# A change to a kernel

A Trainium2 kernel in raw Bass. Each change is traced through the code before it is run; then its result is given, and at the end why.

## The inputs

From the reference program:

~~~python
kernel_name = 'mk_rec_standalone_d1_rec_r8_3a41ec'
~~~

The reference program's inputs, by name, type and shape:

~~~text
r_x: float32 [512, 32, 128]
r_noise: float32 [512, 32, 8]
L0_rec_ln1_w: float32 [128]
L0_rec_ln1_b: float32 [128]
L0_rec_ln2_w: float32 [128]
L0_rec_ln2_b: float32 [128]
L0_rec_Wq: float32 [4, 128, 32]
L0_rec_Wk: float32 [4, 128, 32]
L0_rec_Wv: float32 [4, 128, 32]
L0_rec_Wo: float32 [128, 128]
L0_rec_bo: float32 [128]
L0_rec_Wr: float32 [128, 8]
L0_rec_br: float32 [8]
L0_rec_Wn: float32 [128, 8]
L0_rec_bn: float32 [8]
L0_rec_Wsk: float32 [128, 1]
L0_rec_bsk: float32 [1]
L0_rec_W1: float32 [8, 128, 512]
L0_rec_b1: float32 [8, 512]
L0_rec_W2: float32 [8, 512, 128]
L0_rec_b2: float32 [8, 128]
~~~

## The kernel

This version passes the check below. Parts that the changes do not touch are left out, as marked.

~~~python
from contextlib import ExitStack
import concourse.bass as bass
from concourse import mybir
ALU = mybir.AluOpType
ACT = mybir.ActivationFunctionType
AX = mybir.AxisListType
F32 = mybir.dt.float32
F32R = mybir.dt.float32r
BF16 = mybir.dt.bfloat16
U32 = mybir.dt.uint32
P = 128
EPS = 1e-5
NEG = -1e30
def wait(eng, sem, value):
    if not (isinstance(value, int) and value <= 0):
        eng.wait_ge(sem, value)
def build(nc, x, noise, ln1_w, ln1_b, ln2_w, ln2_b, Wq, Wk, Wv, Wo, bo, Wr, br, Wn, bn, Wsk, bsk,
          W1, b1, W2, b2, out):
    B, T, C = x.shape
    H, _, HS = Wq.shape
    E, _, HF = W1.shape
    K = 2
    N = B * T
    J = 4
    G = J * P
# ... lines 26 to 29 left out
    ER = N + G
    RW = 132
    LW = 96
    NL = 2 * E + 1
    FAR = 1 << 24
# ... lines 35 to 42 left out
    results_t = results.rearrange("(k n p) c -> p k n c", k=K, p=P)
# ... lines 44 to 46 left out
    with ctx:
        def sb(name, shape, dt=F32):
            return ctx.enter_context(nc.sbuf_tensor(name, shape, dt))
        def sem(name):
            return ctx.enter_context(nc.semaphore(name))
        ident = sb("ident", [P, P])
        before = sb("before", [P, P], BF16)
        ones = sb("ones", [P, P], BF16)
        zeros = sb("zeros", [P, P])
# ... lines 56 to 69 stand in the diff
        xres = sb("xres", [P, N // P, C])
        noise_sb = sb("noise_sb", [P, N // P, E])
        gates = sb("gates", [P, N // P, K])
        keep = sb("keep", [P, N // P])
        gdiff = sb("gdiff", [P, N // P])
        gexp = sb("gexp", [P, N // P])
# ... lines 76 to 82 stand in the diff
        log_var = sb("log_var", [P, 2, J])
        rstd0 = sb("rstd0", [P, 2, J])
        newt_a = sb("newt_a", [P, 2, J])
# ... lines 86 to 88 left out
        z1 = sb("z1", [P, 2, J, C])
        z2 = sb("z2", [P, 2, J, C])
        hT = sb("hT", [C, G])
# ... lines 92 to 98 stand in the diff
        psum_row = sb("psum_row", [P, H, J])
        prec = sb("prec", [P, H, J])
        pn = sb("pn", [P, H, J, T])
# ... lines 102 to 108 stand in the diff
        spl = sb("spl", [P, J, E])
        nsp = sb("nsp", [P, J, E])
        noisy = sb("noisy", [P, J, E])
# ... lines 112 to 123 stand in the diff
        blocks_of = sb("blocks_of", [P, E])
        over = sb("over", [P, E, NG])
        steps512 = sb("steps512", [P, NG])
        below = sb("below", [P, E, E])
# ... lines 128 to 140 left out
        fill_u = sb("fill_u", [P, E], U32)
        region_no = sb("region_no", [P, E])
        count = sb("count", [P, E])
# ... lines 144 to 157 left out
        yT = sb("yT", [C, G])
        yin = [hhi[:, 0:K], hhi[:, K:2 * K], hlo[:, 0:K], hlo[:, K:2 * K]]
        yin = [y.rearrange("p k (j c) -> p k j c", c=C).bitcast(F32) for y in yin]
# ... lines 161 to 164 left out
        ps = ctx.enter_context(nc.psum_tensor("ps", [P, 8, 512], F32))
        s_x_in0 = sem("x_in0")
        s_x_in1 = sem("x_in1")
        s_consts_in = sem("consts_in")
        s_biases_in = sem("biases_in")
        s_ident_set = sem("ident_set")
# ... lines 171 to 176 stand in the diff
        s_raw_in = sem("raw_in")
        s_cut_high = sem("cut_high")
        s_cut_low = sem("cut_low")
# ... lines 180 to 184 left out
        s_pay_zeroed = sem("pay_zeroed")
# ... lines 186 to 188 left out
        s_z1 = sem("z1_made")
# ... lines 190 to 193 left out
        s_q_copied = sem("q_copied")
        s_k_made = sem("k_made")
        s_k_copied = sem("k_copied")
# ... lines 197 to 203 stand in the diff
        s_p_sum = sem("p_sum")
        s_p_inv = sem("p_inv")
        s_p_norm = sem("p_norm")
        s_pT_made = sem("pT_made")
        s_o_made = sem("o_made")
# ... lines 209 to 219 stand in the diff
        s_token_next = sem("token_next")
        s_pay_made = sem("pay_made")
        s_word_made = sem("word_made")
        s_sent0 = sem("sent0")
        s_sent1 = sem("sent1")
        s_table = sem("table")
        s_fill_u = sem("fill_u")
# ... lines 227 to 269 left out
        w1_in, w2_in = [s_w1_in0, s_w1_in1, s_w1_in2, s_w1_in3], [s_w2_in0, s_w2_in1, s_w2_in2, s_w2_in3]
        e_in = [s_e_in0, s_e_in1, s_e_in2, s_e_in3]
        res_out = [s_res_out0, s_res_out1, s_res_out2, s_res_out3]
# ... lines 273 to 279 stand in the diff
        pay_u = pay[:].bitcast(U32)
        blank_u = blank[:].bitcast(U32)
# ... lines 282 to 289 left out
        def blocks(eng, body):
            eng.wait_ge(s_table, TABLE)
# ... lines 292 to 299 left out
        def tiles(a, n):
            return a[:, bass.ds(n * J, J), :]
# ... lines 302 to 311 left out
        def apart(eng, *waits):
            known = [(q, v if isinstance(v, int) else eng.to_reg(v)) for q, v in waits]
            if not all(isinstance(v, int) for _, v in known):
                eng.wait_ge(s_pool_consts, 1)
            for q, v in known:
                wait(eng, q, v)
        def live(n):
            return not isinstance(n, int) or 0 <= n < NG
# ... lines 320 to 324 left out
        def upto(n):
            return min(n, NG) if isinstance(n, int) else n
        block = ctx.enter_context(nc.Block())
        @block.sync
        def _(sp):
            def load_x(n, par):
                apart(sp, (s_z1, n - 1))
                sp.dma_start(tiles(xres, n), xt[:, bass.ds(n * J, J), :]).then_inc(x_in[par], 16)
            def zero_results(n):
                sp.dma_start(results[bass.ds(n * K * G, K * G), :].rearrange("(p r) c -> p r c", p=P),
                             zeros[:].unsqueeze(1).to_broadcast([P, K * J, C])).then_inc(s_results_zeroed, 16)
            load_x(0, 0)
            load_x(1, 1)
            sp.dma_start(norm1[:, 0:1], ln1_w.unsqueeze(1)).then_inc(s_consts_in, 16)
            sp.dma_start(norm1[:, 1:2], ln1_b.unsqueeze(1)).then_inc(s_consts_in, 16)
            sp.dma_start(norm2[:, 0:1], ln2_w.unsqueeze(1)).then_inc(s_consts_in, 16)
            sp.dma_start(norm2[:, 1:2], ln2_b.unsqueeze(1)).then_inc(s_consts_in, 16)
# ... lines 342 to 344 left out
            sp.dma_start(wo[:], Wo).then_inc(s_consts_in, 16)
            sp.wait_ge(s_router_zeroed, 1)
# ... lines 347 to 356 stand in the diff
                load_x(n, 0)
                zero_results(n)
# ... lines 359 to 362 left out
            with nc.allow_non_contiguous_dma(reason="a few KB of biases"):
                for e in range(E):
                    sp.dma_start(bias_t[:, e, 0:CH], b1[e].rearrange("(k p) -> p k", p=P)).then_inc(s_biases_in, 16)
                    sp.dma_start(bias_t[:, e, CH:CH + 1], b2[e].unsqueeze(1)).then_inc(s_biases_in, 16)
            sp.wait_ge(s_biases_in, 16 * (4 + 2 * E))
            with nc.allow_non_contiguous_dma(reason="a few KB of biases"):
# ... lines 369 to 376 left out
            sp.wait_ge(s_fill_u, 1)
# ... lines 378 to 384 left out
            sp.wait_ge(s_table, TABLE)
# ... lines 386 to 388 left out
            def load_block(i, slot):
# ... lines 390 to 396 left out
                sp.dma_start(w1x[:, slot].bitcast(F32), wsplit1[bass.ds(at, P), :]).then_inc(w1_in[slot], 16)
                sp.dma_start(w2x[:, slot].bitcast(F32), wsplit2[bass.ds(at, P), :]).then_inc(w2_in[slot], 16)
# ... lines 399 to 401 left out
            def load_results(n, slot):
                apart(sp, (s_f_made, n - 3))
                for k in range(K):
                    sp.dma_start(yin[slot][:, k], results_t[:, k, bass.ds(n * J, J), :]).then_inc(f_in[slot], 16)
# ... lines 406 to 411 left out
        def _(pe):
            def transposes(to, of, ready):
                for j in range(J):
                    m = nc.tensor.transpose(to[:, j * P:(j + 1) * P], of[:, j], ident[:])
                m.then_inc(ready, 1)
            def keep_clock(times):
                for _ in range(times):
                    nc.tensor.matmul(ps[:, 0, 2 * P:4 * P], ones[:], filler[:], start=True, stop=True)
            def step(t, par):
                odd = 1 - par
                n = t
# ... lines 423 to 437 stand in the diff
                if live(n):
                    pe.wait_ge(s_z1, n + 1)
                    wait(pe, s_x1_made, n - 2)
                    transposes(ps[:, 4, :], z1[:, odd], s_z1T_made)
                n = t + 1
                if live(n):
                    pe.wait_ge(s_hT_made, n + 1)
                    nc.tensor.matmul(ps[:, 4, :], wq[:].rearrange("c h s -> c (h s)"), hT[:],
                                     start=True, stop=True).then_inc(s_q_made, 1)
                    wait(pe, s_nT_made, n - 3)
                    nc.tensor.matmul(ps[:, 6, :], wk[:].rearrange("c h s -> c (h s)"), hT[:],
                                     start=True, stop=True).then_inc(s_k_made, 1)
# ... lines 450 to 456 stand in the diff
                                m = nc.tensor.matmul(ps[h * HS:(h + 1) * HS, b, P + j * T:P + (j + 1) * T],
                                                     v_sb[b * T:(b + 1) * T, odd, j, h * HS:(h + 1) * HS],
                                                     pT[b * T:(b + 1) * T, odd, h, j, :], start=True, stop=True,
                                                     tile_position=(b * T, h * HS))
# ... lines 461 to 475 stand in the diff
                if live(n):
                    pe.wait_ge(s_z2, n + 1)
                    wait(pe, s_k_copied, upto(n + 4))
                    transposes(ps[:, 6, :], z2[:, par], s_z2T_made)
                n = t + 1
                if live(n):
                    wait(pe, s_v_copied, n)
                    for j in range(J):
                        m = nc.tensor.matmul(ps[:, 5, j * P:(j + 1) * P], hT[:, j * P:(j + 1) * P],
                                             wv[:].rearrange("c h s -> c (h s)"), start=True, stop=True)
                    m.then_inc(s_v_made, 1)
                n = t - 1
# ... lines 488 to 507 stand in the diff
                wait(pe, s_x32_made, i)
                transposes(ps[:, 5, :], xg[slot][:, :, 0:C], s_xgT_made)
            def rows_out(i):
                wait(pe, s_yT_made, i + 1)
                wait(pe, s_yrow_copied, i)
                transposes(ps[:, 6, :], yT[:].rearrange("c (j p) -> c j p", j=J), s_yrow_made)
            def first_layer(i, slot, c):
# ... lines 515 to 520 left out
                wait(pe, s_h_hi, (i - 1) * CH + c + 1)
                nc.tensor.matmul(ps[:, c, :], w_hi, xhi[:, par], start=True, stop=False)
                nc.tensor.matmul(ps[:, c, :], w_hi, xlo[:, par], start=False, stop=False)
                nc.tensor.matmul(ps[:, c, :], w_lo, xhi[:, par], start=False, stop=True).then_inc(s_h_made, 1)
            def second_layer(i, slot, c):
                w_hi = w2x[:, slot, c * P:(c + 1) * P]
                w_lo = w2x[:, slot, HF + c * P:HF + (c + 1) * P]
                if c == 0:
                    pe.wait_ge(w2_in[slot], quad(i, slot, 16) + 16)
                    wait(pe, s_yT_made, i - 1)
# ... lines 531 to 534 left out
                nc.tensor.matmul(ps[:, bank, :], w_hi, hlo[:, c], start=False, stop=(c == CH - 1)).then_inc(s_y_part, 1)
# ... lines 536 to 544 left out
            pe.wait_ge(s_route, NG * ROUTE)
# ... lines 546 to 555 left out
        def _(act):
# ... lines 557 to 566 left out
            def step(t, par):
                odd = 1 - par
# ... lines 569 to 575 left out
                which = slice(0 if live(t + 2) else 1, 2 if live(t - 2) else 1)
                if live(t + 2) or live(t - 2):
                    act.wait_ge(s_norm, (t + 2) * NORM + 3)
                    nc.scalar.activation(log_var[:, which], var_eps[:, which], ACT.Ln).then_inc(s_norm_log, 1)
                    act.wait_ge(s_norm_log, t + 3)
# ... lines 581 to 587 stand in the diff
                n = t + 1
                if live(n):
                    act.wait_ge(s_z1T_made, n + 1)
                    wait(act, s_v_made, n)
                    nc.scalar.activation(hT[:], ps[:, 4, :], ACT.Identity, bias=norm1[:, 1:2],
                                         scale=norm1[:, 0:1]).then_inc(s_hT_made, 1)
                n = t - 2
                if live(n):
                    act.wait_ge(s_norm, (t + 3) * NORM)
                    wait(act, s_z2T_made, n - 1)
                    norm_rows(z2[:, par], 1, n).then_inc(s_z2, 1)
                n = t + 2
                if live(n):
                    act.wait_ge(s_norm, (t + 3) * NORM)
                    wait(act, s_z1T_made, n - 1)
                    norm_rows(z1[:, par], 0, n).then_inc(s_z1, 1)
                n = t + 1
                if live(n):
                    act.wait_ge(s_q_made, n + 1)
                    wait(act, s_s_made, n)
                    nc.scalar.activation(qT[:], ps[:, 4, :], ACT.Copy).then_inc(s_q_copied, 1)
                    act.wait_ge(s_k_made, n + 1)
                    nc.scalar.activation(kT[:], ps[:, 6, :], ACT.Copy).then_inc(s_k_copied, 1)
                n = t
                if live(n):
                    act.wait_ge(s_s_less, n + 1)
                    wait(act, s_p_norm, n)
                    nc.scalar.activation(probs[:], sc_m[:], ACT.Exp, scale=SCALE).then_inc(s_exp_made, 1)
                n = t - 1
                if live(n):
                    act.wait_ge(s_o_made, n + 1)
                    wait(act, s_wo_made, n)
# ... lines 620 to 622 left out
                if live(n):
                    act.wait_ge(s_z2T_made, n + 1)
                    wait(act, s_logits_made, n)
# ... lines 626 to 628 left out
                if live(n):
                    act.wait_ge(s_v_made, n + 1)
                    wait(act, s_o_made, n - 1)
# ... lines 632 to 634 left out
                if live(n):
                    wait(act, sent[par], pair(n, par, SENT))
                    nc.scalar.activation(pay[:, par, :, :, 0:C], z2[:, par].unsqueeze(1).to_broadcast([P, K, J, C]),
                                         ACT.Copy).then_inc(s_pay_made, 1)
                e = splits(t)
                if e is not None:
                    act.wait_ge(s_raw_in, 32 * (e + 1))
                    wait(act, s_cut_out, 32 * e)
                    nc.scalar.activation(wcut[:, :, 0:HF], raw, ACT.Copy).then_inc(s_cut_high, 1)
            load_raw(0)
            nc.scalar.preload_act_table_set("natural_log_exp_and_others")
            act.wait_ge(s_consts_in, CONSTS)
            act.wait_ge(s_pool_consts, 1)
            pipeline(nc.scalar, step)
            act.wait_ge(s_route, NG * ROUTE)
            nc.scalar.activation(gexp[:], gdiff[:], ACT.Exp).then_inc(s_gate_exp, 1)
            def affine_rows(i):
                act.wait_ge(s_xgT_made, i + 1)
                wait(act, s_x_lo, i)
                nc.scalar.activation(x32[:], ps[:, 5, :], ACT.Identity, bias=norm2[:, 1:2],
                                     scale=norm2[:, 0:1]).then_inc(s_x32_made, 1)
            def experts(i, slot):
                for c in range(CH):
                    act.wait_ge(s_h_made, i * CH + c + 1)
                    wait(act, s_h_lo, i * CH + c - 1)
                    b1_c = w1x[:, slot, 2 * HF + c:2 * HF + c + 1].bitcast(F32)
                    nc.scalar.activation(h32[:, c % 2], ps[:, c, :], ACT.Relu, bias=b1_c).then_inc(s_h32_made, 1)
                    wait(act, s_y_part, (i - 1) * CH + c + 1)
                    nc.scalar.activation(hhi[:, c], ps[:, c, :], ACT.Relu, bias=b1_c).then_inc(s_h_hi, 1)
# ... lines 664 to 667 left out
            def store(n, par):
                act.wait_ge(s_f_made, n + 1)
                act.dma_start(out_t[:, bass.ds(n * J, J), :], fin[:, par]).then_inc(f_out[par], 16)
# ... lines 671 to 676 left out
        def _(dve):
            ev = nc.vector
            def step(t, par):
                odd = 1 - par
                norms = [(w, n) for w, n in ((1, t - 2), (0, t + 2)) if live(n)]
                which = slice(0 if live(t + 2) else 1, 2 if live(t - 2) else 1)
                base = (t + 2) * NORM
# ... lines 684 to 690 stand in the diff
                    if live(t + 2):
                        apart(dve, (x_in[par], pair(t + 2, par, 16) + 16))
                        wait(dve, s_z1, t + 2)
                    for w, n in norms[::-1]:
                        if w == 1:
                            apart(dve, (s_x1_made, n + 1))
                            wait(dve, s_z2, n)
                        for j in range(J):
                            m = ev.bn_stats(stats[:, w, j:j + 1], tile(xres, n, j))
                    m.then_inc(s_norm, 1)
                    apart(dve, (s_norm, base + 1))
                    for w, n in norms:
                        for j in range(J):
                            m = ev.bn_aggr(moments[:, w, j], stats[:, w, j])
                    m.then_inc(s_norm, 1)
# ... lines 706 to 723 stand in the diff
                    dve.wait_ge(s_norm, base + 4)
                    ev.scalar_tensor_tensor(newt_b[:, which], newt_a[:, which], -0.5, var_eps[:, which], ALU.mult,
                                            ALU.mult).then_inc(s_norm, 1)
                    dve.wait_ge(s_norm, base + 5)
                    ev.scalar_tensor_tensor(rstd[:, which], newt_b[:, which], 1.5, rstd0[:, which], ALU.add,
                                            ALU.mult).then_inc(s_norm, 1)
                    dve.wait_ge(s_norm, base + 6)
                    ev.scalar_tensor_tensor(shift[:, which], moments[:, which, :, 0], -1.0, rstd[:, which], ALU.mult,
                                            ALU.mult).then_inc(s_norm, 1)
# ... lines 733 to 806 stand in the diff
                    wait(dve, s_o_made, n - 1)
                    ev.transpose(pT[:, par].rearrange("p h j t -> p (h j t)"),
                                 pn[:].rearrange("p h j t -> p (h j t)")).then_inc(s_pT_made, 1)
                e = splits(t)
                if e is not None:
                    dve.wait_ge(s_cut_high, e + 1)
                    ev.tensor_tensor(wcut[:, :, HF:2 * HF], wraw[:].rearrange("p (w f) -> p w f", w=2),
                                     wcut[:, :, 0:HF].bitcast(F32), ALU.subtract).then_inc(s_cut_low, 1)
# ... lines 815 to 825 stand in the diff
            dve.wait_ge(s_table, 2)
            ev.tensor_reduce(blocks_of[:], over[:], AX.X, ALU.add).then_inc(s_table, 1)
            dve.wait_ge(s_table, 3)
            ev.tensor_tensor(ends3[:], below[:], blocks_of[:].unsqueeze(1).to_broadcast([P, E, E]),
                             ALU.mult).then_inc(s_table, 1)
            dve.wait_ge(s_table, 4)
            ev.tensor_reduce(ends[:], ends3[:], AX.X, ALU.add).then_inc(s_table, 1)
            ev.tensor_scalar(jump[:], blocks_of[:], float(-G), float(ER), ALU.mult, ALU.add).then_inc(s_table, 1)
            dve.wait_ge(s_table, 6)
            ev.tensor_tensor(past[:], ends[:].unsqueeze(1).to_broadcast([P, MG + 1, E]),
                             block_no[:].unsqueeze(2).to_broadcast([P, MG + 1, E]), ALU.is_le).then_inc(s_table, 1)
            dve.wait_ge(s_table, 7)
            ev.tensor_tensor(past_jump[:], past[:], jump[:].unsqueeze(1).to_broadcast([P, MG + 1, E]),
                             ALU.mult).then_inc(s_table, 1)
            ev.tensor_reduce(exp_f[:], past[:], AX.X, ALU.add).then_inc(s_table, 1)
            dve.wait_ge(s_table, 9)
            ev.tensor_reduce(row_part[:], past_jump[:], AX.X, ALU.add).then_inc(s_table, 1)
            ev.tensor_scalar(weights_at[:], exp_f[:], float(E - 1), float(P), ALU.min, ALU.mult).then_inc(s_table, 1)
            dve.wait_ge(s_table, 11)
            ev.scalar_tensor_tensor(rows_at[:], block_no[:], float(G), row_part[:], ALU.mult,
                                    ALU.add).then_inc(s_table, 1)
            ev.tensor_tensor(fours_used[:], fours[:], ends[:, E - 1:E].to_broadcast([P, MG // 4]),
                             ALU.is_lt).then_inc(s_table, 1)
            dve.wait_ge(s_table, 13)
            ev.tensor_reduce(fours_sum[:], fours_used[:], AX.X, ALU.add).then_inc(s_table, 1)
            dve.wait_ge(s_table, 14)
            ev.tensor_scalar(fours_sum[:], fours_sum[:], 1.0, 4.0, ALU.max, ALU.mult).then_inc(s_table, 1)
            dve.wait_ge(s_table, 15)
            ev.tensor_scalar(blocks_more[:], fours_sum[:], -4.0, None, ALU.add).then_inc(s_table, 1)
            dve.wait_ge(s_gate_exp, 1)
            ev.tensor_scalar(gden[:], gexp[:], 1.0, None, ALU.add).then_inc(s_gate, 1)
# ... lines 857 to 859 left out
            ev.tensor_tensor(gates[:, :, 0], gfirst[:], keep[:], ALU.mult).then_inc(s_gate, 1)
            ev.tensor_tensor(gsecond[:], gexp[:], gfirst[:], ALU.mult).then_inc(s_gate, 1)
            dve.wait_ge(s_gate, 4)
            ev.tensor_tensor(gates[:, :, 1], gsecond[:], keep[:], ALU.mult).then_inc(s_gate, 1)
            dve.wait_ge(s_gate, 5)
            def split_rows(i, par):
                dve.wait_ge(s_x32_made, i + 1)
                wait(dve, s_h_made, (i - 1) * CH)
                ev.tensor_copy(xhi[:, par], x32[:]).then_inc(s_x_hi, 1)
                dve.wait_ge(s_x_hi, i + 1)
                ev.tensor_tensor(xlo[:, par], x32[:], xhi[:, par].bitcast(F32), ALU.subtract).then_inc(s_x_lo, 1)
            def copy_yT(i, slot):
                dve.wait_ge(s_y_part, (i + 1) * CH)
                wait(dve, s_yrow_made, i)
                ev.tensor_scalar(yT[:], ps[:, Y_BANKS[slot % 2], :], w2x[:, slot, 2 * HF:2 * HF + 1].bitcast(F32), None,
                                 ALU.add).then_inc(s_yT_made, 1)
            def copy_rows(i, slot):
                dve.wait_ge(s_yrow_made, i + 1)
                wait(dve, res_out[slot], quad(i, slot, 16 * J))
                ev.tensor_copy(yrow[slot].rearrange("p j c -> p (j c)"), ps[:, 6, :]).then_inc(s_yrow_copied, 1)
            def keep_words(i, slot):
                dve.wait_ge(e_in[slot], quad(i, slot, 16) + 16)
                wait(dve, res_out[slot], quad(i, slot, 16 * J))
                ev.tensor_copy(words[:, slot], xg[slot][:, :, C].bitcast(U32)).then_inc(s_words_kept, 1)
            def experts(i, slot):
                par = slot % 2
                for c in range(CH):
# ... lines 887 to 889 left out
                    wait(dve, s_y_part, (i - 1) * CH + c + 1)
                    ev.tensor_tensor(hlo[:, c], h32[:, c % 2], hhi[:, c].bitcast(F32), ALU.subtract).then_inc(s_h_lo, 1)
# ... lines 892 to 902 left out
            def combine(n, slot):
                par = slot % 2
                dve.wait_ge(f_in[slot], quad(n, slot, 16 * K) + 16 * K)
# ... lines 906 to 910 left out
                wait(dve, f_out[par], pair(n, par, 16))
                for j in range(J):
                    m = ev.scalar_tensor_tensor(fin[:, par, j:j + 1], yin[slot][:, 1, j:j + 1],
                                                tile(gates, n, j)[:, 0, 1:2], half[:, par, j:j + 1], ALU.mult, ALU.add)
# ... lines 915 to 919 left out
                    combine(n + d, d)
        @block.gpsimd
# ... lines 922 to 927 stand in the diff
            g.memset(below[:], 1.0).then_inc(s_mask_set, 1)
            g.memset(ones[:], 1.0)
# ... lines 930 to 937 stand in the diff
            g.iota(block_no[:], [[1, MG + 1]], base=0, channel_multiplier=0, allow_small_or_imprecise_dtypes=True)
            pool.wait_ge(s_ident_set, 1)
            g.affine_select(ident[:], ident[:], pattern=[[-1, P]], compare_op=ALU.not_equal, fill=1.0, base=0,
                            channel_multiplier=1)
            pool.wait_ge(s_mask_set, 3)
            g.affine_select(in_batch[:], in_batch[:], pattern=[[-T, NB], [-1, T]], compare_op=ALU.is_ge, fill=NEG,
                            base=0, channel_multiplier=1).then_inc(s_batch_mask, 1)
            pool.wait_ge(s_batch_mask, 1)
            g.affine_select(in_batch[:], in_batch[:], pattern=[[-T, NB], [0, T]], compare_op=ALU.is_ge, fill=0.0,
                            base=0, channel_multiplier=1)
            g.affine_select(before[:], before[:], pattern=[[1, P]], compare_op=ALU.is_gt, fill=0.0, base=0,
                            channel_multiplier=-1)
            g.affine_select(below[:], below[:], pattern=[[1, E], [-1, E]], compare_op=ALU.is_ge, fill=0.0, base=0,
                            channel_multiplier=0).then_inc(s_pool_consts, 1)
            g.iota(token[:], [[N, K], [P, J]], base=0, channel_multiplier=1,
                   allow_small_or_imprecise_dtypes=True).then_inc(s_token_next, 1)
            g.memset(pay[:], 0.0).then_inc(s_pay_zeroed, 1)
            g.memset(blank[:], 0.0).then_inc(s_blank_set, 1)
            pool.wait_ge(s_blank_set, 1)
# ... lines 957 to 973 stand in the diff
                                (s_token_next, n + 1))
# ... lines 975 to 981 stand in the diff
                            g.indirect_dma_start(rows, bass.IndirectOffsetOnAxis(
                                ap=rows_of[:, odd, k * J + j:k * J + j + 1], axis=0),
# ... lines 984 to 990 stand in the diff
                for j in range(J):
                    g.indirect_dma_start(results, bass.IndirectOffsetOnAxis(
                        ap=words[:, slot, j:j + 1], axis=0),
                        yrow[slot][:, j, :], None, bounds_check=K * N - 1,
# ... lines 995 to 1020 left out
~~~

## The check

Each version is built for the chip and then run in the instruction-level simulator with its race detector on. The run must end, and the outputs must be finite and agree with the reference within bounds. A version can fail by a data race, a semaphore race, a deadlock, NaN or inf, wrong values, a read of memory that it has not written, or a refusal by the build. The simulator fills memory that was never written with NaN and refuses most reads of bytes that still belong to an earlier tile.

## Change 1, to the kernel above

~~~diff
--- before.py
+++ after.py
@@ -56,14 +56,18 @@
         filler = sb("filler", [P, 2 * P], BF16)
         causal = sb("causal", [P, T])
         in_batch = sb("in_batch", [P, NB, T])
-        expert_no = sb("expert_no", [P, E])
+        expert_no = sb("expert_no", [P, E + 1])
+        ident16 = sb("ident16", [P, P], BF16)
+        mask16 = sb("mask16", [P, J, T], BF16)
+        bias_f = sb("bias_f", [P, LW + C])
+        bias_r = sb("bias_r", [P, LW + C])
+        bias_h = sb("bias_h", [P, LW + C], BF16)
+        bias3 = sb("bias3", [P, LW + C], BF16)
         wq = sb("wq", [C, H, HS])
         wk = sb("wk", [C, H, HS])
         wv = sb("wv", [C, H, HS])
         wo = sb("wo", [C, C])
         wrouter = sb("wrouter", [C, LW])
-        brouter = sb("brouter", [P, NL])
-        bo_row = sb("bo_row", [P, C])
         norm1 = sb("norm1", [C, 2])
         norm2 = sb("norm2", [C, 2])
         one = sb("one", [P, 1])
@@ -76,7 +80,7 @@
         gden = sb("gden", [P, N // P])
         gfirst = sb("gfirst", [P, N // P])
         gsecond = sb("gsecond", [P, N // P])
-        fill = sb("fill", [P, E])
+        fill = sb("fill", [P, E + 1])
         stats = sb("stats", [P, 2, J, 6])
         moments = sb("moments", [P, 2, J, 2])
         var_eps = sb("var_eps", [P, 2, J])
@@ -92,7 +96,6 @@
         qT = sb("qT", [C, G])
         kT = sb("kT", [C, G])
         v_sb = sb("v_sb", [P, 2, J, C])
-        sc = sb("sc", [P, H, J, T])
         sc_m = sb("sc_m", [P, H, J, T])
         smax = sb("smax", [P, H, J])
         probs = sb("probs", [P, H, J, T])
@@ -102,7 +105,6 @@
         pT = sb("pT", [P, 2, H, J, T])
         oT = sb("oT", [C, J, NB, T])
         nT = sb("nT", [C, G])
-        logit = sb("logit", [P, J, NL])
         nabs = sb("nabs", [P, J, E])
         nexp = sb("nexp", [P, J, E])
         nlog = sb("nlog", [P, J, E])
@@ -112,12 +114,10 @@
         top = sb("top", [P, J, 8])
         top_i = sb("top_i", [P, J, 8], U32)
         top_f = sb("top_f", [P, K, J])
-        far = sb("far", [P, J])
-        row_sum = sb("row_sum", [P, K * J])
-        hot = sb("hot", [P, K, J, E])
-        hot_any = sb("hot_any", [P, J, E], BF16)
-        rowno = sb("rowno", [P, J, E])
-        rowhot = sb("rowhot", [P, K * J, E])
+        hot = sb("hot", [P, K, J, E + 1])
+        hot_any = sb("hot_any", [P, J, E + 1], BF16)
+        rowno = sb("rowno", [P, J, E + 1])
+        rowhot = sb("rowhot", [P, K, J, E + 1])
         rows_of = sb("rows_of", [P, 2, K * J], U32)
         token = sb("token", [P, K, J])
         pay = sb("pay", [P, 2, K, J, RW])
@@ -171,6 +171,9 @@
         s_batch_mask = sem("batch_mask")
         s_causal_made = sem("causal_made")
         s_mask_set = sem("mask_set")
+        s_mask16 = sem("mask16_made")
+        s_bias_zero = sem("bias_zero")
+        s_bias_cut = sem("bias_cut")
         s_pool_consts = sem("pool_consts")
         s_router_zeroed = sem("router_zeroed")
         s_noise_in = sem("noise_in")
@@ -197,7 +200,6 @@
         s_v_made = sem("v_made")
         s_v_copied = sem("v_copied")
         s_s_made = sem("s_made")
-        s_s_masked = sem("s_masked")
         s_s_max = sem("s_max")
         s_s_less = sem("s_less")
         s_exp_made = sem("exp_made")
@@ -209,11 +211,11 @@
         s_oT_made = sem("oT_made")
         s_wo_made = sem("wo_made")
         s_x1_made = sem("x1_made")
-        s_bo_added = sem("bo_added")
         s_z2T_made = sem("z2T_made")
         s_nT_made = sem("nT_made")
         s_logits_made = sem("logits_made")
         s_route = sem("route")
+        s_noise_abs = sem("noise_abs")
         s_noise_exp = sem("noise_exp")
         s_noise_log = sem("noise_log")
         s_rank_made = sem("rank_made")
@@ -273,7 +275,9 @@
         f_in, f_out = [s_f_in0, s_f_in1, s_f_in2, s_f_in3], [s_f_out0, s_f_out1]
         Y_BANKS = (4, 7)
         NORM = 7
-        ROUTE = 18
+        ROUTE = 14
+        E1 = E + 1
+        BIAS = 6
         SENT = 16 * K * J
         CONSTS = 16 * 11
         TABLE = 16
@@ -347,10 +351,11 @@
             sp.dma_start(wrouter[:, 0:E], Wr).then_inc(s_consts_in, 16)
             sp.dma_start(wrouter[:, E:2 * E], Wn).then_inc(s_consts_in, 16)
             sp.dma_start(wrouter[:, 2 * E:NL], Wsk).then_inc(s_consts_in, 16)
-            sp.dma_start(bo_row[:], bo.partition_broadcast(P)).then_inc(s_biases_in, 16)
-            sp.dma_start(brouter[:, 0:E], br.partition_broadcast(P)).then_inc(s_biases_in, 16)
-            sp.dma_start(brouter[:, E:2 * E], bn.partition_broadcast(P)).then_inc(s_biases_in, 16)
-            sp.dma_start(brouter[:, 2 * E:NL], bsk.partition_broadcast(P)).then_inc(s_biases_in, 16)
+            sp.wait_ge(s_bias_zero, 2)
+            sp.dma_start(bias_f[:, LW:LW + C], bo.partition_broadcast(P)).then_inc(s_biases_in, 16)
+            sp.dma_start(bias_f[:, 0:E], br.partition_broadcast(P)).then_inc(s_biases_in, 16)
+            sp.dma_start(bias_f[:, E:2 * E], bn.partition_broadcast(P)).then_inc(s_biases_in, 16)
+            sp.dma_start(bias_f[:, 2 * E:NL], bsk.partition_broadcast(P)).then_inc(s_biases_in, 16)
             sp.dma_start(noise_sb[:], noise_t).then_inc(s_noise_in, 16)
             sp.wait_ge(s_zeros_set, 1)
             with sp.Fori(2, NG - 1, 2) as n:
@@ -423,15 +428,18 @@
                 if live(n):
                     apart(pe, (s_k_copied, n + 1),
                               (s_oT_made, n - 1),
-                              (s_s_masked, n))
+                              (s_s_less, n))
+                    keep_clock(8)
+                    for h in range(H):
+                        nc.tensor.matmul(ps[:, h, 0:P], ident16[:], mask16[:].rearrange("p j t -> p (j t)"),
+                                         start=True, stop=False)
                     for j in range(J):
-                        keep_clock(2)
                         for b in range(NB):
                             for h in range(H):
                                 at = slice(j * P + b * T, j * P + (b + 1) * T)
                                 m = nc.tensor.matmul(ps[b * T:(b + 1) * T, h, j * T:(j + 1) * T],
                                                      qT[h * HS:(h + 1) * HS, at], kT[h * HS:(h + 1) * HS, at],
-                                                     start=True, stop=True,
+                                                     start=False, stop=(j == J - 1),
                                                      tile_position=(h * HS, b * T))
                     m.then_inc(s_s_made, 1)
                 n = t + 1
@@ -450,7 +458,7 @@
                 n = t - 1
                 if live(n):
                     apart(pe, (s_pT_made, n + 1),
-                              (s_s_masked, upto(n + 2)))
+                              (s_s_less, upto(n + 2)))
                     for j in range(J):
                         for h in range(H):
                             for b in range(NB):
@@ -461,15 +469,15 @@
                     m.then_inc(s_o_made, 1)
                 n = t - 3
                 if live(n):
-                    pe.wait_ge(s_route, n * ROUTE + 12)
+                    pe.wait_ge(s_route, n * ROUTE + 10)
                     wait(pe, s_route, n * ROUTE)
                     for j in range(J):
-                        rank = ps[:, 7, 384 + j * E:384 + (j + 1) * E]
+                        rank = ps[:, 7, 384 + j * E1:384 + (j + 1) * E1]
                         nc.tensor.matmul(rank, before[:], hot_any[:, j, :], start=True, stop=(j == 0))
                         for i in range(j):
                             nc.tensor.matmul(rank, ones[:], hot_any[:, i, :], start=False, stop=(i == j - 1))
                     for j in range(J):
-                        m = nc.tensor.matmul(ps[:, 7, 416:416 + E], ones[:], hot_any[:, j, :],
+                        m = nc.tensor.matmul(ps[:, 7, 384 + J * E1:384 + (J + 1) * E1], ones[:], hot_any[:, j, :],
                                              start=(j == 0), stop=(j == J - 1))
                     m.then_inc(s_rank_made, 1)
                 n = t - 2
@@ -488,20 +496,28 @@
                 if live(n):
                     pe.wait_ge(s_oT_made, n + 1)
                     wait(pe, s_q_copied, upto(n + 3))
+                    nc.tensor.matmul(ps[:, 4, :].rearrange("p (j c) -> p j c", j=J), ones[:],
+                                     bias3[:, LW:LW + C].unsqueeze(1).to_broadcast([P, J, C]),
+                                     start=True, stop=False)
                     for j in range(J):
                         m = nc.tensor.matmul(ps[:, 4, j * P:(j + 1) * P], oT[:, j].rearrange("c b t -> c (b t)"),
-                                             wo[:], start=True, stop=True)
+                                             wo[:], start=False, stop=(j == J - 1))
                     m.then_inc(s_wo_made, 1)
                 n = t - 2
                 if live(n):
                     pe.wait_ge(s_nT_made, n + 1)
                     wait(pe, s_route, n * ROUTE)
+                    nc.tensor.matmul(ps[:, 7, 0:J * LW].rearrange("p (j l) -> p j l", j=J), ones[:],
+                                     bias3[:, 0:LW].unsqueeze(1).to_broadcast([P, J, LW]),
+                                     start=True, stop=False)
                     for j in range(J):
                         m = nc.tensor.matmul(ps[:, 7, j * LW:(j + 1) * LW], nT[:, j * P:(j + 1) * P], wrouter[:],
-                                             start=True, stop=True)
+                                             start=False, stop=(j == J - 1))
                     m.then_inc(s_logits_made, 1)
             pe.wait_ge(s_pool_consts, 1)
             pe.wait_ge(s_consts_in, CONSTS)
+            pe.wait_ge(s_mask16, 2)
+            pe.wait_ge(s_bias_cut, BIAS)
             pipeline(nc.tensor, step)
             def rows_in(i, slot):
                 pe.wait_ge(e_in[slot], quad(i, slot, 16) + 16)
@@ -581,7 +597,10 @@
                     nc.scalar.activation(rstd0[:, which], log_var[:, which], ACT.Exp, scale=-0.5).then_inc(s_norm_r0, 1)
                 n = t - 3
                 if live(n):
-                    act.wait_ge(s_route, n * ROUTE + 2)
+                    act.wait_ge(s_logits_made, n + 1)
+                    logit = ps[:, 7, 0:J * LW].rearrange("p (j l) -> p j l", j=J)
+                    nc.scalar.activation(nabs[:], logit[:, :, E:2 * E], ACT.Abs).then_inc(s_noise_abs, 1)
+                    act.wait_ge(s_noise_abs, n + 1)
                     nc.scalar.activation(nexp[:], nabs[:], ACT.Exp, scale=-1.0).then_inc(s_noise_exp, 1)
                     act.wait_ge(s_noise_exp, n + 1)
                     nc.scalar.activation(nlog[:], nexp[:], ACT.Ln, bias=one[:]).then_inc(s_noise_log, 1)
@@ -684,7 +703,6 @@
                 n = t - 2
                 if live(n):
                     dve.wait_ge(s_wo_made, n + 1)
-                    dve.wait_ge(s_bo_added, n + 1)
                     ev.tensor_tensor(tiles(xres, n), ps[:, 4, :].rearrange("p (j c) -> p j c", j=J), tiles(xres, n),
                                      ALU.add).then_inc(s_x1_made, 1)
                 if norms:
@@ -706,18 +724,12 @@
                 n = t - 3
                 if live(n):
                     dve.wait_ge(s_logits_made, n + 1)
-                    ev.tensor_tensor(logit[:], ps[:, 7, 0:J * LW].rearrange("p (j l) -> p j l", j=J)[:, :, 0:NL],
-                                     brouter[:].unsqueeze(1).to_broadcast([P, J, NL]), ALU.add).then_inc(s_route, 1)
+                    logit = ps[:, 7, 0:J * LW].rearrange("p (j l) -> p j l", j=J)
+                    ev.tensor_scalar(keep[:, bass.ds(n * J, J)], logit[:, :, 2 * E], 0.0, None,
+                                     ALU.is_le).then_inc(s_route, 1)
                 if norms:
                     dve.wait_ge(s_norm, base + 2)
                     ev.tensor_scalar(var_eps[:, which], moments[:, which, :, 1], EPS, None, ALU.add).then_inc(s_norm, 1)
-                n = t - 3
-                if live(n):
-                    dve.wait_ge(s_route, n * ROUTE + 1)
-                    zn = logit[:, :, E:2 * E]
-                    ev.scalar_tensor_tensor(nabs[:], zn, -1.0, zn, ALU.mult, ALU.max).then_inc(s_route, 1)
-                    ev.tensor_scalar(keep[:, bass.ds(n * J, J)], logit[:, :, 2 * E], 0.0, None,
-                                     ALU.is_le).then_inc(s_route, 1)
                 if norms:
                     dve.wait_ge(s_norm_r0, t + 3)
                     ev.tensor_tensor(newt_a[:, which], rstd0[:, which], rstd0[:, which], ALU.mult).then_inc(s_norm, 1)
@@ -733,74 +745,70 @@
                 n = t
                 if live(n):
                     dve.wait_ge(s_s_made, n + 1)
-                    ev.tensor_tensor(sc[:], ps[:, 0:H, 0:P].rearrange("p h (j u) -> p h j u", u=T),
-                                     causal[:].unsqueeze(1).unsqueeze(1).to_broadcast([P, H, J, T]),
-                                     ALU.add).then_inc(s_s_masked, 1)
-                    dve.wait_ge(s_s_masked, n + 1)
-                    ev.tensor_reduce(smax[:], sc[:], AX.X, ALU.max).then_inc(s_s_max, 1)
+                    sc = ps[:, 0:H, 0:P].rearrange("p h (j u) -> p h j u", u=T)
+                    ev.tensor_reduce(smax[:], sc, AX.X, ALU.max).then_inc(s_s_max, 1)
                     dve.wait_ge(s_s_max, n + 1)
                     wait(dve, s_exp_made, n)
-                    ev.tensor_tensor(sc_m[:], sc[:], smax[:].unsqueeze(3).to_broadcast([P, H, J, T]),
+                    ev.tensor_tensor(sc_m[:], sc, smax[:].unsqueeze(3).to_broadcast([P, H, J, T]),
                                      ALU.subtract).then_inc(s_s_less, 1)
                 n = t - 3
                 if live(n):
-                    zn = logit[:, :, E:2 * E]
+                    logit = ps[:, 7, 0:J * LW].rearrange("p (j l) -> p j l", j=J)
                     dve.wait_ge(s_noise_log, n + 1)
                     if isinstance(n, int) and n == 0:
                         dve.wait_ge(s_noise_in, 16)
-                    ev.scalar_tensor_tensor(spl[:], zn, 0.0, nlog[:], ALU.max, ALU.add).then_inc(s_route, 1)
-                    dve.wait_ge(s_route, n * ROUTE + 4)
+                    ev.scalar_tensor_tensor(spl[:], logit[:, :, E:2 * E], 0.0, nlog[:], ALU.max,
+                                            ALU.add).then_inc(s_route, 1)
+                    dve.wait_ge(s_route, n * ROUTE + 2)
                     ev.tensor_tensor(nsp[:], spl[:], tiles(noise_sb, n), ALU.mult).then_inc(s_route, 1)
-                    dve.wait_ge(s_route, n * ROUTE + 5)
+                    dve.wait_ge(s_route, n * ROUTE + 3)
                     ev.tensor_tensor(noisy[:], nsp[:], logit[:, :, 0:E], ALU.add).then_inc(s_route, 1)
-                    apart(dve, (s_route, n * ROUTE + 6))
+                    apart(dve, (s_route, n * ROUTE + 4))
                     for j in range(J):
                         m = ev.max(top[:, j], noisy[:, j])
                     m.then_inc(s_route, 1)
-                    apart(dve, (s_route, n * ROUTE + 7))
+                    apart(dve, (s_route, n * ROUTE + 5))
                     for j in range(J):
                         m = ev.max_index(top_i[:, j], top[:, j], noisy[:, j])
                     m.then_inc(s_route, 1)
                     ev.tensor_tensor(gdiff[:, bass.ds(n * J, J)], top[:, :, 1], top[:, :, 0],
                                      ALU.subtract).then_inc(s_route, 1)
-                    dve.wait_ge(s_route, n * ROUTE + 8)
+                    dve.wait_ge(s_route, n * ROUTE + 6)
                     ev.scalar_tensor_tensor(top_f[:], top_i[:, :, 0:K].rearrange("p j k -> p k j"), 1.0,
                                             keep[:, bass.ds(n * J, J)].unsqueeze(1).to_broadcast([P, K, J]),
                                             ALU.add, ALU.mult).then_inc(s_route, 1)
-                    dve.wait_ge(s_route, n * ROUTE + 10)
+                    dve.wait_ge(s_route, n * ROUTE + 8)
                     ev.tensor_tensor(hot[:].rearrange("p k j e -> p (k j) e"),
-                                     top_f[:].rearrange("p k j -> p (k j)").unsqueeze(2).to_broadcast([P, K * J, E]),
-                                     expert_no[:].unsqueeze(1).to_broadcast([P, K * J, E]),
+                                     top_f[:].rearrange("p k j -> p (k j)").unsqueeze(2).to_broadcast([P, K * J, E1]),
+                                     expert_no[:].unsqueeze(1).to_broadcast([P, K * J, E1]),
                                      ALU.is_equal).then_inc(s_route, 1)
-                    dve.wait_ge(s_route, n * ROUTE + 11)
+                    dve.wait_ge(s_route, n * ROUTE + 9)
                     wait(dve, s_rank_made, n)
                     ev.tensor_tensor(hot_any[:], hot[:, 0], hot[:, 1], ALU.add).then_inc(s_route, 1)
-                    ev.tensor_scalar(far[:], keep[:, bass.ds(n * J, J)], -float(FAR), float(FAR), ALU.mult,
-                                     ALU.add).then_inc(s_route, 1)
                 n = t
                 if live(n):
                     dve.wait_ge(s_exp_made, n + 1)
                     ev.tensor_reduce(psum_row[:], probs[:], AX.X, ALU.add).then_inc(s_p_sum, 1)
                     dve.wait_ge(s_p_sum, n + 1)
-                    wait(dve, s_p_norm, n)
                     ev.reciprocal(prec[:], psum_row[:]).then_inc(s_p_inv, 1)
+                    dve.wait_ge(s_p_inv, n + 1)
+                    ev.tensor_tensor(pn[:], probs[:], prec[:].unsqueeze(3).to_broadcast([P, H, J, T]),
+                                     ALU.mult).then_inc(s_p_norm, 1)
                 n = t - 3
                 if live(n):
                     dve.wait_ge(s_rank_made, n + 1)
-                    ev.tensor_tensor(rowno[:], ps[:, 7, 384:384 + J * E].rearrange("p (j e) -> p j e", e=E),
-                                     fill[:].unsqueeze(1).to_broadcast([P, J, E]), ALU.add).then_inc(s_route, 1)
-                    dve.wait_ge(s_route, n * ROUTE + 14)
-                    for k in range(K):
-                        m = ev.tensor_tensor(rowhot[:, k * J:(k + 1) * J], hot[:, k], rowno[:], ALU.mult)
-                    m.then_inc(s_route, 1)
-                    ev.tensor_tensor(fill[:], fill[:], ps[:, 7, 416:416 + E], ALU.add).then_inc(s_route, 1)
-                    dve.wait_ge(s_route, n * ROUTE + 15)
-                    ev.tensor_reduce(row_sum[:], rowhot[:], AX.X, ALU.add).then_inc(s_route, 1)
-                    dve.wait_ge(s_route, n * ROUTE + 17)
+                    ev.tensor_tensor(rowno[:], ps[:, 7, 384:384 + J * E1].rearrange("p (j e) -> p j e", e=E1),
+                                     fill[:].unsqueeze(1).to_broadcast([P, J, E1]), ALU.add).then_inc(s_route, 1)
+                    dve.wait_ge(s_route, n * ROUTE + 11)
+                    ev.tensor_tensor(rowhot[:], hot[:], rowno[:].unsqueeze(1).to_broadcast([P, K, J, E1]),
+                                     ALU.mult).then_inc(s_route, 1)
+                    ev.tensor_tensor(fill[:], fill[:], ps[:, 7, 384 + J * E1:384 + (J + 1) * E1],
+                                     ALU.add).then_inc(s_route, 1)
+                    dve.wait_ge(s_route, n * ROUTE + 12)
                     wait(dve, sent[odd], pair(n, odd, SENT))
-                    ev.tensor_tensor(rows_of[:, odd].rearrange("p (k j) -> p k j", k=K),
-                                     row_sum[:].rearrange("p (k j) -> p k j", k=K),
-                                     far[:].unsqueeze(1).to_broadcast([P, K, J]), ALU.add).then_inc(s_route, 1)
+                    with nc.allow_low_precision(reason="whole numbers below 2**24 + 1"):
+                        ev.tensor_reduce(rows_of[:, odd].rearrange("p (k j) -> p k j", k=K), rowhot[:], AX.X,
+                                         ALU.add).then_inc(s_route, 1)
                 n = t
                 if live(n):
                     dve.wait_ge(s_p_norm, n + 1)
@@ -815,11 +823,22 @@
             dve.wait_ge(s_pool_consts, 1)
             ev.tensor_reduce(causal[:], in_batch[:].rearrange("p b u -> p u b"), AX.X, ALU.add).then_inc(s_causal_made, 1)
             dve.wait_ge(s_causal_made, 1)
+            ev.tensor_copy(mask16[:], causal[:].unsqueeze(1).to_broadcast([P, J, T])).then_inc(s_mask16, 1)
+            ev.tensor_copy(ident16[:], ident[:]).then_inc(s_mask16, 1)
             dve.wait_ge(s_biases_in, 16 * 4)
+            ev.tensor_copy(bias_h[:], bias_f[:]).then_inc(s_bias_cut, 1)
+            dve.wait_ge(s_bias_cut, 1)
+            ev.tensor_copy(bias3[0:1], bias_h[0:1]).then_inc(s_bias_cut, 1)
+            ev.tensor_tensor(bias_r[:], bias_f[:], bias_h[:], ALU.subtract).then_inc(s_bias_cut, 1)
+            dve.wait_ge(s_bias_cut, 3)
+            ev.tensor_copy(bias_h[:], bias_r[:]).then_inc(s_bias_cut, 1)
+            dve.wait_ge(s_bias_cut, 4)
+            ev.tensor_copy(bias3[32:33], bias_h[32:33]).then_inc(s_bias_cut, 1)
+            ev.tensor_tensor(bias3[64:65], bias_r[64:65], bias_h[64:65], ALU.subtract).then_inc(s_bias_cut, 1)
             pipeline(nc.vector, step)
             dve.wait_ge(s_route, NG * ROUTE)
-            ev.tensor_copy(fill_u[:], fill[:]).then_inc(s_fill_u, 1)
-            ev.tensor_tensor(count[:], fill[:], region_no[:], ALU.subtract).then_inc(s_table, 1)
+            ev.tensor_copy(fill_u[:], fill[:, 1:E1]).then_inc(s_fill_u, 1)
+            ev.tensor_tensor(count[:], fill[:, 1:E1], region_no[:], ALU.subtract).then_inc(s_table, 1)
             dve.wait_ge(s_table, 1)
             ev.tensor_tensor(over[:], count[:].unsqueeze(2).to_broadcast([P, E, NG]),
                              steps512[:].unsqueeze(1).to_broadcast([P, E, NG]), ALU.is_gt).then_inc(s_table, 1)
@@ -922,6 +941,8 @@
         def _(pool):
             g = nc.gpsimd
             g.memset(wrouter[:], 0.0).then_inc(s_router_zeroed, 1)
+            g.memset(bias_f[:], 0.0).then_inc(s_bias_zero, 1)
+            g.memset(bias3[:], 0.0).then_inc(s_bias_zero, 1)
             g.memset(ident[:], 0.0).then_inc(s_ident_set, 1)
             g.memset(in_batch[:], 0.0).then_inc(s_mask_set, 1)
             g.memset(before[:], 1.0).then_inc(s_mask_set, 1)
@@ -930,8 +951,9 @@
             g.memset(one[:], 1.0)
             g.memset(filler[:], 1.0)
             g.memset(zeros[:], 0.0).then_inc(s_zeros_set, 1)
-            g.iota(expert_no[:], [[1, E]], base=1, channel_multiplier=0, allow_small_or_imprecise_dtypes=True)
-            g.iota(fill[:], [[ER, E]], base=0, channel_multiplier=0, allow_small_or_imprecise_dtypes=True)
+            g.iota(expert_no[:], [[1, E1]], base=0, channel_multiplier=0, allow_small_or_imprecise_dtypes=True)
+            g.iota(fill[:, 1:E1], [[ER, E]], base=0, channel_multiplier=0, allow_small_or_imprecise_dtypes=True)
+            g.memset(fill[:, 0:1], float(FAR))
             g.iota(region_no[:], [[ER, E]], base=0, channel_multiplier=0, allow_small_or_imprecise_dtypes=True)
             g.iota(steps512[:], [[G, NG]], base=0, channel_multiplier=0, allow_small_or_imprecise_dtypes=True)
             g.iota(fours[:], [[4, MG // 4]], base=0, channel_multiplier=0, allow_small_or_imprecise_dtypes=True)
@@ -957,17 +979,6 @@
             g.iota(blank_u[:, :, C:C + 1], [[0, J]], base=FAR, channel_multiplier=0).then_inc(s_blank_word, 1)
             def step(t, par):
                 odd = 1 - par
-                n = t + 2
-                if live(n):
-                    apart(pool, (s_z1, n + 1))
-                    g.tensor_tensor(tiles(xres, n), tiles(xres, n), bo_row[:].unsqueeze(1).to_broadcast([P, J, C]),
-                                    ALU.add).then_inc(s_bo_added, 1)
-                n = t
-                if live(n):
-                    apart(pool, (s_p_inv, n + 1),
-                                (s_pT_made, n))
-                    g.tensor_tensor(pn[:], probs[:], prec[:].unsqueeze(3).to_broadcast([P, H, J, T]),
-                                    ALU.mult).then_inc(s_p_norm, 1)
                 n = t - 3
                 if live(n):
                     apart(pool, (sent[odd], pair(n, odd, SENT)),
@@ -975,7 +986,7 @@
                     g.tensor_copy(pay_u[:, odd, :, :, C], token[:]).then_inc(s_word_made, 1)
                     apart(pool, (s_word_made, n + 1))
                     g.tensor_scalar(token[:], token[:], float(G), None, ALU.add).then_inc(s_token_next, 1)
-                    apart(pool, (s_route, n * ROUTE + 18),
+                    apart(pool, (s_route, n * ROUTE + ROUTE),
                                 (s_pay_made, n + 1))
                     for k in range(K):
                         for j in range(J):
@@ -984,7 +995,6 @@
                                 pay[:, odd, k, j, :], None, bounds_check=E * ER - 1,
                                 oob_is_err=False).then_inc(sent[odd], 16)
             pool.wait_ge(s_pay_zeroed, 1)
-            pool.wait_ge(s_biases_in, 16 * 4)
             pipeline(nc.gpsimd, step)
             def scatter(i, slot):
                 apart(pool, (s_yrow_copied, i + 1))
~~~

### Trace

1. Hunks in order.
- SBUF: `expert_no`, `fill`, `hot`, `hot_any`, `rowno`, `rowhot` widen to E+1; new `ident16`, `mask16`, `bias_f/r/h`, `bias3`; `brouter`, `bo_row`, `sc`, `logit`, `far`, `row_sum` go.
- Semaphores: new `s_mask16`, `s_bias_zero`, `s_bias_cut`, `s_noise_abs`; `s_s_masked`, `s_bo_added` go; ROUTE 18 to 14, BIAS 6.
- SP: bias DMAs go into `bias_f` after `s_bias_zero` 2.
- PE scores: mask matmul into banks 0..H-1, columns 0:128, `start=True`, then tiled score matmuls with `start=False`; waits move to `s_s_less`.
- PE rank: bank 7, columns 384 + j·E1; waits route +10.
- PE wo and logits: a bias matmul opens bank 4 and bank 7, then accumulation.
- ACT: new Abs reading bank 7.
- DVE: `keep`, `spl`, `noisy` read bank 7; `smax`, `sc_m` read banks 0..3; `pn` moves from Pool to DVE; `rows_of` by reduce.
- DVE prologue: mask and bias splitting. Pool: memsets, iotas, two step blocks removed.

2. Sizes. The old total sat at column 416 = 384 + 4·E, so E = 8 and E1 = 9. The logits fill 0:4·96 = 0:384. Ranks fill 384:420, the total 420:429, inside the 512 columns of bank 7. With T = 32, `mask16` flattens to 128 columns, matching `ps[:, h, 0:P]`.

3. Count of `s_route` increments per group n on DVE: `keep` 1, `spl` 2, `nsp` 3, `noisy` 4, `max` 5, `max_index` 6, `gdiff` 7, `top_f` 8, `hot` 9, `hot_any` 10, `rowno` 11, `rowhot` 12, `fill` 13, `rows_of` 14. The total equals ROUTE. Each wait matches its producer: +2 before `nsp`, +3 before `noisy`, +4, +5, +6 before `top_f` (which also passes `keep` at 1), +8 before `hot`, +9 before `hot_any`, +10 on PE, +11 before `rowhot`, +12 before `rows_of`. Pool waits +14.

4. Bias prologue. `s_bias_cut` increments: `bias_h` 1, `bias3[0:1]` 2, `bias_r` 3, `bias_h` again 4, `bias3[32:33]` 5, `bias3[64:65]` 6, equal to BIAS. Is `bias_h` overwritten while being read? `dve.wait_ge(s_bias_cut, 3)` stands before the second copy. Columns NL:LW of `bias_f` are zeroed by Pool, and SP waits `s_bias_zero` 2 before its DMAs; DVE waits `s_biases_in` 64. `bias3` is zeroed on all partitions, so `ones` times `bias3` sums three rows, the bias in three bf16 pieces. The two inputs of the last subtract both start at partition 64.

5. Bank 7, writers and readers. PE writes the logits of group n in step t = n+2 and increments `s_logits_made` to n+1. In step t = n+3 two engines now read them.
- ACT: `act.wait_ge(s_logits_made, n + 1)` then `activation(nabs[:], logit[:, :, E:2 * E], ACT.Abs)`, reading columns j·96+8 : j·96+16 on all 128 partitions.
- DVE: `dve.wait_ge(s_logits_made, n + 1)` then `tensor_scalar(keep[...], logit[:, :, 2 * E], ...)`, reading column j·96+16 on all 128 partitions.
Before the change only DVE read bank 7, and ACT waited `s_route` n·ROUTE + 2 and read SBUF. That wait is removed.

6. Does any semaphore order the Abs against the `keep` read? Take n = 0, t = 3, base = 35.
- DVE order: x1 add, `bn_stats` (`s_norm` 36), `bn_aggr` (37), `keep`, then `var_eps` (38).
- ACT order: `wait_ge(s_norm, 38)`, Ln, Exp for `rstd0`, then the Abs.
The wait value is (t+2)·NORM + 3 = 38, which is the increment of `var_eps`, the DVE instruction issued after `keep`. So ACT's Abs follows the completion of a DVE instruction later than `keep`. The Trainium skill, PSUM — Partial Sum Buffer, calls the VectorE queue strict FIFO. It does not say that the later instruction's completion proves the earlier read ended, so this edge holds only on in-order completion. Under that reading, the middle trips are ordered.

7. The last trip. The routing block is live for n = NG−1 at t = NG+2. There `live(t + 2)` and `live(t - 2)` are both false when t is a Python int, since t−2 = NG. `norms` is empty, DVE issues no `var_eps`, and ACT skips `wait_ge(s_norm, ...)`. What else does ACT wait on before the Abs? Only `s_logits_made` NG, plus whatever lines 569 to 575 hold, which are left out. DVE in that step skips the x1 add (n = t−2 not live) and goes straight to `wait_ge(s_logits_made, NG)` and `keep`. Both engines are released by the same PE increment and read bank 7 on all four quadrants with nothing between them. No ACT wait from step t−1 can cover a DVE instruction of step t that itself waits on the last PE logits. The same page states that two engines on one bank and quadrant collide, read against read included, even on disjoint columns. The `pipeline` body is left out, but the `live` and `upto` tests show that the tail steps run with int indices.

8. Other bank 7 pairs. `spl` and `noisy` follow `s_noise_log` n+1, which follows the Abs through `s_noise_abs` and `s_noise_exp`. The rank matmuls wait route +10, after all logit reads. The logits matmul of group n waits route n·14, past `rowno` (11) and `fill` (13) of group n−1, and through `spl` past the Abs. These pairs are ordered.

9. Scores. The mask matmul with `start=True` clears the bank's bits and sets them on columns 0:128, so the tiled matmuls add onto the mask. `keep_clock(8)` with `start=True` on bank 0 now runs before the mask matmuls, so it clears no open group. `s_s_less` n covers both DVE reads of group n−1. Each h writes its own bank from its own row tile. The full-array mask write precedes them in matmul program order.

10. `pn` on DVE. The removed wait on `s_pT_made` n guarded the transpose read of group n−1. Now the writer of step n follows `s_exp_made` n+1, which follows `s_s_less` n+1, a later DVE instruction than that transpose. The exp waits `s_p_norm` n before overwriting `probs`. The transpose keeps `wait_ge(s_p_norm, n + 1)`.

11. Skipped tokens. `top_f` = 0 matches column 0 in both k, so the row is FAR plus a rank, above `bounds_check`, and it is dropped with `oob_is_err=False`. Rounding above 2^24 keeps it out of range. The uint32 reduce output sits inside `allow_low_precision`.

12. Weighing. Counts, bias values, mask accumulation and routing values close. The bank 7 reads by ACT and DVE are ordered in middle steps only through `var_eps`, and in the final routing step, t = NG+2, no printed line orders them. The forecast is a PSUM bank conflict between the Abs and the `keep` read, reported as a data race. A build refusal of the broadcast matmul operands or the uint32 reduce is a lesser possibility that the printed lines do not establish.

Verdict before the run: it fails with a data race (chance of passing: 27 in 100).

### Result

The version failed with a data race.

~~~text
RaceCondition: Single-core race (core 0)
WRITE(pay) without proper synchronization with prior op WRITE(pay) which is Pool instruction #30, but this WRITE is only synchronized with Pool instructions through #28.
Prior Instruction I-6200 :  PL Memset out=[dt.float32@pay_set:[[2112, 128], [1, 2112]]] mode=Const constant=0  update:S[pay_zeroed]++1
Current Instruction I-3372 : ACT Activation out=[dt.float32@pay_set:[[2112, 128], [132, 8], [1, 128]]] in=[dt.float32@z2_set:[[1024, 128], [0, 2], [1, 512]], 0, 1, 0] func=ActivationFunctionType.Copy  update:S[pay_made]++1
~~~

## Trying a fix

The message pairs Pool #30, `g.memset(pay[:], 0.0)` with `s_pay_zeroed`, against the ACT copy of `z2` into `pay` that increments `s_pay_made`. ACT is covered only through Pool #28, which fits its `act.wait_ge(s_pool_consts, 1)`: the `before`/`below` setup ends there, then come the `token` iota and the memset. Before the change, Pool passed `s_pay_zeroed` and then raised `s_bo_added` and `s_p_norm`. DVE waited for both before making `x1`, from which `z2` came, so the copy inherited the order. Removing Pool's two step blocks cut that chain; the remaining Pool work of a group comes after `s_pay_made`. The trace's step 7 concerned another pair. A repair can put the memset before ACT's first copy: one wait on `s_pay_zeroed` before ACT's pipeline does so for both halves of `pay`.

~~~diff
--- before.py
+++ after.py
@@ -665,4 +665,5 @@
             act.wait_ge(s_consts_in, CONSTS)
             act.wait_ge(s_pool_consts, 1)
+            act.wait_ge(s_pay_zeroed, 1)
             pipeline(nc.scalar, step)
             act.wait_ge(s_route, NG * ROUTE)
~~~

The wait orders every ACT copy into `pay` after Pool #30. It cannot deadlock: the memset follows only Pool setup waits, none of which needs ACT's pipeline, and no count changes. Pool's own word writes already follow `s_pay_zeroed`. The remaining risks are another order that the removed Pool blocks carried into left-out lines, and the bank 7 reads of step 7, which this patch leaves alone. The counts of the trace hold, so a pass is likelier than not. Chance of passing: 80 in 100.

The patched version failed with a data race.

~~~text
PsumBankConflict: PSUM bank conflict (core 0): Activation READ(ps) and the earlier DVE READ(ps) both use PSUM bank 7, partitions 0-31, and nothing orders them: the earlier instruction is DVE instruction #1554 and engine Activation is only synchronized with DVE instructions through #1553. Two engines may not access one 2048-byte PSUM bank within the same 32-partition quadrant at the same time, reads included and whether or not their bytes overlap (here partitions 0-127 on DVE and 0-127 on Activation): the bank is one single-ported RAM per partition and the hardware does not arbitrate. On trn2 the NEFF runs to completion and NRT reports TRAINIUM_NC_ERROR_TYPE_PSUM_COLLISION (NRT_EXEC_COMPLETED_WITH_ERR, code 1004), a colliding read can return corrupted data and a colliding Activation or DVE write is mostly dropped; measured for every pairing of a PE write, an Activation read or write and a DVE read or write in one block, clean across quadrants and across banks. Order the two with a semaphore wait, or put them on different banks. (neuron-cc's scheduler fences such pairs, in a pass conco
~~~

### A second try, on top of the first

The `pay` race is gone; a second fault that it hid now shows. Two reads of bank 7 meet: DVE #1554, and an ACT instruction synchronized only through DVE #1553. The printed message is cut at its end and gives neither source line, but step 7 names the likely pair: ACT's `activation(nabs[:], logit[:, :, E:2 * E], ACT.Abs)` and DVE's `keep` comparison at t = NG + 2. There `norms` is empty, so ACT has no `s_norm` wait, and one `s_logits_made` increment releases both engines. The change set this off by replacing `act.wait_ge(s_route, n * ROUTE + 2)` with the wait on `s_logits_made`. The repair can put Abs after `keep`, which makes the group's first `s_route` increment: a wait for n * ROUTE + 1. DVE's next bank 7 read, in `spl`, already follows Abs through `s_noise_log`.

~~~diff
--- before.py
+++ after.py
@@ -599,4 +599,5 @@
                 if live(n):
                     act.wait_ge(s_logits_made, n + 1)
+                    act.wait_ge(s_route, n * ROUTE + 1)
                     logit = ps[:, 7, 0:J * LW].rearrange("p (j l) -> p j l", j=J)
                     nc.scalar.activation(nabs[:], logit[:, :, E:2 * E], ACT.Abs).then_inc(s_noise_abs, 1)
~~~

DVE raises n * ROUTE + 1 at `keep`, and increment + 2 comes from `spl`, which needs `s_noise_log` and so follows ACT's wait. The count is therefore exact and no circle arises: the old code waited on `s_route` at this same place. The score reads of banks 0 to 3 are separated from ACT by `s_s_less` and `s_o_made`. What remains is a fault in left-out lines or wrong values from the new accumulation. Chance of passing: 86 in 100.

The patched version passed the check.

The run confirms the two waits together; the patched version was not run on a chip. It cures both faults. The overlap of Abs and `keep` that it rules out in the last trip was the second fault itself. Moving `g.memset(pay[:], 0.0)` ahead of the `s_pool_consts` increment would also order the first pair. The first try's "the remaining Pool work of a group comes after `s_pay_made`" is false: the word copy and the `token` add precede that wait, but ACT's first copy into each half of `pay` waits on neither.

## Why change 1 failed

The rule comes from the Trainium skill, Trainium Architecture — The Big Picture: engines synchronize only through semaphores. It holds for a write after a write too. Before the change, Pool's `s_bo_added` and `s_p_norm`, both incremented after the memset, protected the copy. The second fault falls under the rule in step 7: two engines' reads of one bank and quadrant need an order too. On a chip nothing orders the first pair either, and a late memset would zero copied rows. The memset is issued early; how often it would land late was not measured.

The trace in hindsight. The outcome was right, but the first fault reported was not the one forecast. Step 1 noted "two step blocks removed" and no step followed `s_bo_added`. Step 10 missed that Pool's `s_p_norm` also ordered ACT behind the memset. Steps 7 and 12 forecast the bank 7 conflict. It showed once the `pay` race was gone, and the wait that orders Abs after `keep` removed it, which bears them out, although the message names no trip. The counts 14, 6 and 38 hold. Step 7 rested on left-out ACT lines and the `pipeline` body, and step 2 inferred T = 32. The build accepted the broadcast matmul operands and the uint32 reduce, and the patched version's values agree with the reference.

To carry over. When a change removes an engine's loop work or moves it to another engine, list that engine's remaining reads and writes, in its prologue as well as in its loop, that the removed semaphores ordered, and find a remaining order for each conflicting access from another engine. When a change gives an engine a new read of a PSUM bank, do the same for every other engine's access to that bank and quadrant, in the last trips too.
